# A change to a kernel

A Trainium2 kernel in Tile for eight cores. Each change is traced through the code before it is run; then its result is given, and at the end why.

## The inputs

The reference program's inputs, by name, type and shape, before any split over the cores:

~~~text
L0_attn_a_x: bfloat16 [2, 2048, 256]
L0_attn_a_w_qkv: bfloat16 [256, 768]
L0_attn_a_w_out: bfloat16 [256, 256]
L0_attn_a_pos_bias: bfloat16 [44, 16]
L0_attn_a_scale_embed: bfloat16 [44, 16]
L0_attn_a_if_gain: bfloat16 [16]
L0_attn_b_Wqkv: bfloat16 [256, 768]
L0_attn_b_Wo: bfloat16 [256, 256]
L0_ffn_W1: bfloat16 [8, 1024, 256]
L0_ffn_b1: bfloat16 [8, 1024]
L0_ffn_W2: bfloat16 [8, 256, 1024]
L0_ffn_b2: bfloat16 [8, 256]
~~~

## The kernel

This version passes the check below.

~~~python
import numpy as np
import ml_dtypes
import concourse.bass as bass
from concourse import mybir
BF = mybir.dt.bfloat16
F32 = mybir.dt.float32
AF = mybir.ActivationFunctionType
ALU = mybir.AluOpType
GROUP = [list(range(8))]
DIAG = [128, 96, 384]
EPS = 1e-5
def input_shard_spec():
    w = ("core_a", "core_b", "hbm")
    return {
        "L0_ffn_W1": (w, None, None),
        "L0_ffn_b1": (w, None),
        "L0_ffn_W2": (w, None, None),
        "L0_ffn_b2": (w, None),
    }
def _consts():
    p = np.arange(128)
    c = {}
    c["ident"] = np.eye(128)
    c["hmask"] = (p[:, None] // 16 == np.arange(8)[None, :]).astype(float)
    c["pmask"] = ((p[:, None] // 16) % 2 == np.arange(2)[None, :]).astype(float)
    gs = np.zeros((128, 128))
    gm = np.zeros((128, 2))
    for h in range(16):
        gs[h, p // 16 == h % 8] = 1.0
        gm[h, h // 8] = 1.0
    c["gsel"] = gs
    c["gmask"] = gm
    return c
def _rope():
    inv = 1.0 / 10000.0 ** (np.arange(0, 16, 2, dtype=np.float32) / 16)
    fr = np.outer(np.arange(2048, dtype=np.float32), inv)
    emb = np.concatenate([fr, fr], -1)
    e = np.arange(128) % 16
    tab = np.stack([np.cos(emb).T[e], np.sin(emb).T[e]], 1)
    return tab.reshape(128, 2, 4, 512).transpose(2, 0, 1, 3)
def kernel(tc, ins, outs):
    nc = tc.nc
    bf = ml_dtypes.bfloat16
    cdict = _consts()
    offs, n = {}, 0
    for k, v in cdict.items():
        offs[k] = (n, n + v.shape[1])
        n += v.shape[1]
    cb_dram = nc.inline_tensor(np.concatenate(list(cdict.values()), 1).astype(bf), name="cbf")
    rope_dram = nc.inline_tensor(_rope().astype(bf), name="crope")
    fl = np.ones((8, 128, 2), np.float32)
    for r in (0, 4):
        fl[r, :, 0] = 0.0
        fl[r, :96, 1] = 0.0
    flag_dram = nc.inline_tensor(fl, name="cflag")
    x_d = ins["L0_attn_a_x"].rearrange("b t c -> (b t) c")
    out_d = outs[0].rearrange("b t c -> (b t) c")
    pid = nc.sync.partition_id()
    pidv = nc.vector.partition_id()
    with tc.sbuf_pool(name="per", bufs=1) as per, tc.sbuf_pool(name="wk", bufs=2) as wk, \
            tc.psum_pool(name="psm", bufs=1) as psm, \
            tc.tile_pool(name="dr", bufs=1, space=bass.MemoryType.DRAM) as dr:
        cnt = [0]
        state = {"mm": [6, 7, 0, 1, 2, 3], "i": 0}
        def bank(b, shape, dt=F32):
            cnt[0] += 1
            return psm.tile(shape, dt, name=f"ps{cnt[0]}", offset=2048 * b)
        def mm(shape, dt=F32):
            l = state["mm"]
            state["i"] += 1
            return bank(l[state["i"] % len(l)], shape, dt)
        def AP(t, dims):
            return bass.AP(tensor=t.tensor, offset=t.offset, ap=[list(t.ap[0])] + dims)
        xb = per.tile([128, 7, 256], BF, name="xb")
        hs = nc.s_assert_within((pid * 512 + 3712) & 4095, 0, 3712,
                                skip_runtime_bounds_check_because="a multiple of 512 plus 128, modulo 4096, is at most 3712")
        nc.sync.dma_start(out=xb[:, 0:3, :], in_=x_d[bass.ds(hs, 384), :].rearrange("(n p) c -> p n c", p=128))
        x_own = x_d[bass.ds(pid * 512, 512), :].rearrange("(n p) c -> p n c", p=128)
        nc.sync.dma_start(out=xb[:, 3:4, :], in_=x_own[:, 0:1, :])
        nc.sync.dma_start(out=xb[:, 4:7, :], in_=x_own[:, 1:4, :])
        flg = per.tile([128, 2], F32, name="flg")
        nc.sync.dma_start(out=flg[:], in_=flag_dram[bass.ds(pid, 1), :, :].rearrange("o p c -> (o p) c"))
        cb = per.tile([128, n], BF, name="cb")
        nc.scalar.dma_start(out=cb[:], in_=cb_dram[:, :])
        wa = per.tile([128, 2, 768], BF, name="wa")
        nc.scalar.dma_start(out=wa[:], in_=ins["L0_attn_a_w_qkv"].rearrange("(k p) n -> p k n", p=128))
        sem_in = per.tile([44, 16], BF, name="sem_in")
        nc.scalar.dma_start(out=sem_in[:], in_=ins["L0_attn_a_scale_embed"][:, :])
        pbr = per.tile([1, 704], BF, name="pbr")
        nc.scalar.dma_start(out=pbr[:], in_=ins["L0_attn_a_pos_bias"].rearrange("(o a) b -> o (a b)", o=1))
        gain = per.tile([16, 1], BF, name="gain")
        nc.scalar.dma_start(out=gain[:], in_=ins["L0_attn_a_if_gain"].rearrange("(a b) -> a b", b=1))
        z = wk.tile([128, 2688], BF, name="Ph")
        nc.gpsimd.memset(z[:], 0.0)
        Dm = [dr.tile([128, 2688], BF, name=f"Dm{i}") for i in range(4)]
        Dh = dr.tile([40, 1280], BF, name="Dh")
        nc.sync.dma_start(out=Dh[:, :], in_=z[0:40, 0:1280])
        nc.sync.dma_start(out=Dm[0][:, :], in_=z[:])
        w1 = per.tile([128, 8, 256], BF, name="w1")
        nc.scalar.dma_start(out=w1[:], in_=ins["L0_ffn_W1"].rearrange("g (k p) n -> p (g k) n", p=128))
        w2 = per.tile([128, 2, 1024], BF, name="w2")
        nc.scalar.dma_start(out=w2[:], in_=ins["L0_ffn_W2"].rearrange("g (k p) n -> p (g k) n", p=128))
        wo_raw = per.tile([128, 2, 256], BF, name="wo_raw")
        nc.scalar.dma_start(out=wo_raw[:], in_=ins["L0_attn_a_w_out"].rearrange("(k p) n -> p k n", p=128))
        b1n = per.tile([8, 128], BF, name="b1n")
        nc.sync.dma_start(out=b1n[:], in_=ins["L0_ffn_b1"].rearrange("g (k p) -> (g k) p", p=128))
        b2 = per.tile([1, 256], BF, name="b2")
        nc.sync.dma_start(out=b2[:], in_=ins["L0_ffn_b2"][:, :])
        wbq = per.tile([128, 2, 768], BF, name="wbq")
        nc.scalar.dma_start(out=wbq[:], in_=ins["L0_attn_b_Wqkv"].rearrange("(k p) n -> p k n", p=128))
        tabs = per.tile([128, 2, 512], BF, name="tabs")
        nc.sync.dma_start(out=tabs[:], in_=rope_dram[bass.ds(pid & 3, 1), :, :, :].rearrange("o p s t -> (o p) s t"))
        for i in range(1, 4):
            nc.sync.dma_start(out=Dm[i][:, :], in_=z[:])
        wob = per.tile([128, 2, 256], BF, name="wob")
        nc.scalar.dma_start(out=wob[:], in_=ins["L0_attn_b_Wo"].rearrange("(k p) n -> p k n", p=128))
        def C(k):
            return cb[:, offs[k][0]:offs[k][1]]
        ident = C("ident")
        nhalf = per.tile([128, 8], F32, name="nhalf")
        nc.vector.memset(nhalf[:], -0.5)
        ones1 = per.tile([1, 128], BF, name="ones1")
        nc.vector.memset(ones1[:], 1.0)
        zrow = per.tile([1, 272], BF, name="zrow")
        nc.vector.memset(zrow[:], 0.0)
        kT = per.tile([128, 2, 896], BF, name="kT")
        qe = per.tile([128, 2, 600], BF, name="qe")
        qo = per.tile([128, 2, 600], BF, name="qo")
        for t_ in (qe, qo):
            nc.vector.memset(t_[:, :, 0:40], 0.0)
            nc.vector.memset(t_[:, :, 548:600], 0.0)
        V = per.tile([128, 12, 16, 17], BF, name="V")
        nc.gpsimd.memset(V[:, :, :, 16:17], 1.0)
        pmf = per.tile([128, 2], F32, name="pmf")
        nc.gpsimd.tensor_copy(pmf[:], C("pmask"))
        x1 = per.tile([128, 4, 256], F32, name="x1")
        x2 = per.tile([128, 4, 256], F32, name="x2")
        M = per.tile([128, 2, 256], BF, name="M")
        bM = per.tile([1, 256], BF, name="bM")
        woa = per.tile([128, 2, 256], BF, name="woa")
        def ln_stats(xs, nb, nm):
            st = wk.tile([128, nb, 6], F32, name="st" + nm)
            mv = wk.tile([128, nb, 2], F32, name="mv" + nm)
            for b in range(nb):
                nc.vector.bn_stats(st[:, b, :], xs(b))
            for b in range(nb):
                nc.vector.bn_aggr(mv[:, b, :], st[:, b, :])
            ve = wk.tile([128, nb], F32, name="ve" + nm)
            nc.vector.tensor_scalar(ve[:], mv[:, :, 1], EPS, None, op0=ALU.add)
            rs = wk.tile([128, nb], F32, name="rs" + nm)
            nc.gpsimd.tensor_tensor(rs[:], ve[:], nhalf[:, 0:nb], op=ALU.pow)
            return mv, rs
        def norm_T(x, mv, rs, b, dst, nm, act, bk=None):
            xn = wk.tile([128, 256], BF, name="xn" + nm)
            nc.vector.tensor_scalar(xn[:], x, mv[:, b, 0:1], rs[:, b:b + 1], op0=ALU.subtract, op1=ALU.mult)
            tp = mm([128, 2, 128], BF) if bk is None else bank(bk, [128, 2, 128], BF)
            for k in range(2):
                nc.tensor.transpose(tp[:, k, :], xn[:, 128 * k:128 * k + 128], ident)
            (nc.scalar.copy if act else nc.vector.tensor_copy)(dst, tp[:])
        def ffn_blk(x, dst, nm, bk, act):
            mv, rs = ln_stats(lambda b: x, 1, nm)
            xT_ = wk.tile([128, 2, 128], BF, name="fT" + nm)
            norm_T(x, mv, rs, 0, xT_[:], nm, act, bk)
            ps = bank(bk, [128, 256])
            nc.tensor.matmul(ps[:], lhsT=ones1[:], rhs=bM[:], start=True, stop=False)
            for k in range(2):
                nc.tensor.matmul(ps[:], lhsT=xT_[:, k, :], rhs=M[:, k, :], start=False, stop=(k == 1))
            nc.vector.tensor_tensor(dst, ps[:], x, op=ALU.add)
        def attn_out(src, wo, xres, xdst, nm, bk, act):
            rec = wk.tile([128, 16], F32, name="rec" + nm)
            nc.vector.reciprocal(rec[:], src[:, :, 16])
            at = wk.tile([128, 16, 16], BF, name="at" + nm)
            nc.vector.tensor_tensor(at[:], src[:, :, 0:16], AP(rec[:], [[1, 16], [0, 16]]), op=ALU.mult)
            tp = bank(bk, [128, 2, 128], BF)
            for k in range(2):
                nc.tensor.transpose(tp[:, k, :], at[:, 8 * k:8 * k + 8, :].rearrange("p a b -> p (a b)"), ident)
            aT = wk.tile([128, 2, 128], BF, name="aT" + nm)
            (nc.scalar.copy if act else nc.vector.tensor_copy)(aT[:], tp[:])
            ps = bank(bk, [128, 256])
            for k in range(2):
                nc.tensor.matmul(ps[:], lhsT=aT[:, k, :], rhs=wo[:, k, :], start=(k == 0), stop=(k == 1))
            nc.vector.tensor_tensor(xdst, ps[:], xres, op=ALU.add)
        xT = per.tile([128, 2, 896], BF, name="xT")
        def qproj(a, b):
            for ct in range(2):
                ps = mm([128, 512])
                for k in range(2):
                    nc.tensor.matmul(ps[:, 0:b - a], lhsT=wa[:, k, 128 * ct:128 * ct + 128], rhs=xT[:, k, 384 + a:384 + b], start=(k == 0), stop=(k == 1))
                nc.vector.tensor_copy(qe[:, ct, 40 + a:40 + b], ps[:, 0:b - a])
                nc.scalar.copy(qo[:, ct, 39 + a:39 + b], ps[:, 0:b - a])
        def kproj(a, b):
            for ct in range(2):
                ps = mm([128, 512])
                for k in range(2):
                    nc.tensor.matmul(ps[:, 0:b - a], lhsT=wa[:, k, 256 + 128 * ct:384 + 128 * ct], rhs=xT[:, k, a:b], start=(k == 0), stop=(k == 1))
                nc.scalar.copy(kT[:, ct, a:b], ps[:, 0:b - a])
        def vproj(b):
            a, nt = (128 * b, 128) if b < 7 else ((384 - 96 + 128 * (b - 7), 128) if b < 11 else (344, 40))
            ps = mm([128, 256])
            for k in range(2):
                nc.tensor.matmul(ps[0:nt, :], lhsT=xT[:, k, a:a + nt], rhs=wa[:, k, 512:768], start=(k == 0), stop=(k == 1))
            src = ps[0:nt, :].rearrange("p (h d) -> p h d", d=16)
            if b in (0, 1, 2, 7, 11):
                f = 1 if b == 7 else 0
                nc.scalar.activation(V[0:nt, b, :, 0:16], src, AF.Copy, scale=flg[0:nt, f:f + 1])
            else:
                nc.scalar.copy(V[0:nt, b, :, 0:16], src)
        mvA, rsA = ln_stats(lambda b: xb[:, b, :], 4, "a")
        for b in (3, 2, 1, 0):
            norm_T(xb[:, b, :], mvA, rsA, b, xT[:, :, 128 * b:128 * b + 128], "a", act=True)
        sprep = per.tile([44, 8, 16], BF, name="sprep")
        nc.gpsimd.tensor_copy(sprep[:], AP(sem_in[:], [[0, 8], [1, 16]]))
        seps = mm([128, 64])
        nc.tensor.matmul(seps[:, 0:44], lhsT=sprep[:].rearrange("p a b -> p (a b)"), rhs=ident[0:44, 0:44], start=True, stop=True)
        sew = per.tile([128, 44], F32, name="sew")
        nc.vector.tensor_scalar(sew[:], seps[:, 0:44], 1.0, 0.25, op0=ALU.add, op1=ALU.mult)
        wse = per.tile([128, 44, 8], BF, name="wse")
        nc.gpsimd.tensor_tensor(wse[:], AP(C("hmask"), [[0, 44], [1, 8]]), AP(sew[:], [[1, 44], [0, 8]]), op=ALU.mult)
        for b in (0, 1, 2, 7, 11):
            f = 1 if b == 7 else 0
            nc.gpsimd.tensor_scalar(V[:, b, :, 16], V[:, b, :, 16], flg[:, f:f + 1], None, op0=ALU.mult)
        mvH, rsH = ln_stats(lambda b: xb[:, 4 + b, :], 3, "h")
        for b in range(3):
            norm_T(xb[:, 4 + b, :], mvH, rsH, b, xT[:, :, 512 + 128 * b:640 + 128 * b], "h", act=(b != 0))
        kproj(256, 640)
        qproj(0, 256)
        kproj(0, 256)
        def prep_ffn():
            w2T = wk.tile([128, 8, 256], BF, name="w2T", bufs=1)
            for o8 in range(8):
                tp = mm([128, 2, 128], BF)
                for k in range(2):
                    nc.tensor.transpose(tp[:, k, :], w2[:, k, 128 * o8:128 * o8 + 128], ident)
                nc.scalar.copy(w2T[:, o8, :].rearrange("p (a b) -> p a b", a=2), tp[:])
            b1p = mm([128, 8], BF)
            nc.tensor.transpose(b1p[:], b1n[:], ident[0:8, 0:8])
            b1T = per.tile([128, 8], BF, name="b1T")
            nc.scalar.copy(b1T[:], b1p[:])
            for k in range(2):
                ps = mm([128, 256])
                for o8 in range(8):
                    nc.tensor.matmul(ps[:], lhsT=w1[:, o8, 128 * k:128 * k + 128], rhs=w2T[:, o8, :], start=(o8 == 0), stop=(o8 == 7))
                nc.scalar.copy(M[:, k, :], ps[:])
            ps = mm([1, 256])
            for o8 in range(8):
                nc.tensor.matmul(ps[:], lhsT=b1T[:, o8:o8 + 1], rhs=w2T[:, o8, :], start=(o8 == 0), stop=False)
            nc.tensor.matmul(ps[:], lhsT=ident[0:1, 0:1], rhs=b2[:], start=False, stop=True)
            nc.scalar.copy(bM[:], ps[:])
            grhs = per.tile([16, 2], BF, name="grhs")
            gf = per.tile([16, 1], F32, name="gf")
            nc.gpsimd.tensor_copy(gf[:], gain[:])
            nc.gpsimd.tensor_scalar(grhs[:], C("gmask")[0:16, :], gf[:, 0:1], None, op0=ALU.mult)
            gps = mm([128, 2])
            nc.tensor.matmul(gps[:], lhsT=C("gsel")[0:16, :], rhs=grhs[:], start=True, stop=True)
            gv = per.tile([128, 2], F32, name="gv")
            nc.scalar.copy(gv[:], gps[:])
            for k in range(2):
                nc.scalar.activation(woa[:, k, :], wo_raw[:, k, :], AF.Copy, scale=gv[:, k:k + 1])
        wrot = per.tile([128, 2, 2, 16, 16], BF, name="wrot")
        def prep_wrot():
            for k in range(2):
                src = wbq[:, k, 0:512].rearrange("p (w h d) -> p w h d", d=16, w=2)
                nc.gpsimd.tensor_scalar(wrot[:, k, :, :, 0:8], src[:, :, :, 8:16], -1.0, None, op0=ALU.mult)
                nc.gpsimd.tensor_copy(wrot[:, k, :, :, 8:16], src[:, :, :, 0:8])
        Phs = {}
        Phh = per.tile([40, 80, 16], BF, name="Phh")
        def scores_a(prod, lo, nt, pt, halo):
            for hf, (s0, s1) in enumerate(((0, 32), (32, 44))):
                sc = bank(4 + hf, [128, 512])
                w = 16 * (s1 - s0)
                nc.tensor.matmul(sc[0:nt, 0:w], lhsT=ones1[:, 0:nt], rhs=pbr[:, 16 * s0:16 * s1], start=True, stop=False, skip_group_check=True)
                order = list(range(s0, min(s1, 41), 2)) + list(range(s0 + 1, min(s1, 41), 2)) + list(range(max(s0, 41), s1))
                if halo:
                    order = [sl for sl in order if sl < 41]
                for ct in range(2):
                    for sl in order:
                        c0 = 16 * (sl - s0) + 8 * ct
                        nc.tensor.matmul(sc[0:nt, c0:c0 + 8], lhsT=prod[ct][:, sl, lo:lo + nt], rhs=wse[:, sl, :],
                                         start=False, stop=(ct == 1 and sl == order[-1]), skip_group_check=True)
                nc.scalar.activation(pt[0:nt, 16 * s0:16 * s1], sc[0:nt, 0:w], AF.Exp)
        def skew(dram, pitch, pt, nt, hold):
            sk = bass.AP(tensor=dram.tensor, offset=dram.offset, ap=[[pitch + 16, nt], [1, 656]])
            nc.sync.dma_start(out=sk, in_=pt[0:nt, 0:656])
            nc.sync.dma_start(out=hold[:].rearrange("p t h -> p (t h)"), in_=dram)
        def block_a1(i):
            n0 = 168 if i == 0 else 128
            s_lo = -40 if i == 0 else 128 * i
            prod = [wk.tile([128, 44, 168], BF, name="prod", bufs=3) for _ in range(2)]
            d = n0 - 128
            for ct in range(2):
                for par in range(2):
                    ns = 21 - par
                    qs = (qe, qo)[par][:, ct, s_lo + 40:s_lo + 40 + n0]
                    kk = kT[:, ct, 384 + s_lo:384 + s_lo + n0]
                    pieces = [(nc.vector, 0, 10), (nc.vector, 10, ns)]
                    if ct == 1 and par == 1:
                        pieces = [(nc.vector, 0, 10), (nc.gpsimd, 10, 15), (nc.gpsimd, 15, 20)]
                    for (eng, j0, j1) in pieces:
                        eng.tensor_tensor(prod[ct][:, par + 2 * j0:par + 2 * j1 - 1:2, 0:n0],
                                          bass.AP(tensor=qs.tensor, offset=qs.offset + 2 * j0, ap=[list(qs.ap[0]), [2, j1 - j0], [1, n0]]),
                                          AP(kk, [[0, j1 - j0], [1, n0]]), op=ALU.mult)
                kd = kT[:, ct, 384 + 128 * i - 128:384 + 128 * i]
                qd = qe[:, ct, 40 + 128 * i:168 + 128 * i]
                nc.gpsimd.tensor_tensor(prod[ct][:, 41:43, d:n0], AP(qd, [[0, 2], [1, 128]]), AP(kd, [[32, 2], [1, 128]]), op=ALU.mult)
                nc.gpsimd.tensor_tensor(prod[ct][:, 43, d:n0], qd, kT[:, ct, 128 * i:128 + 128 * i], op=ALU.mult)
            if i == 0:
                pth = wk.tile([40, 704], BF, name="pth")
                scores_a(prod, 0, 40, pth, True)
                skew(Dh[:, :], 1280, pth, 40, Phh)
            pt = wk.tile([128, 704], BF, name="pt")
            scores_a(prod, d, 128, pt, False)
            Phs[i] = wk.tile([128, 168, 16], BF, name="Ph")
            skew(Dm[i][:, :], 2688, pt, 128, Phs[i])
            Wd = wk.tile([128, 3, 16, 17], BF, name="Wd")
            for di in range(3):
                vb = {0: 2, 1: 7, 2: 0}[di] + i
                pp_ = pt[:, 656 + 16 * di:672 + 16 * di]
                nc.gpsimd.tensor_tensor(Wd[:, di], V[:, vb], AP(pp_, [[1, 16], [0, 17]]), op=ALU.mult)
            return Wd
        xg = per.tile([128, 4, 2, 128], BF, name="xg")
        def block_a2(i, Wd):
            bk = 6 + i % 2
            act = i == 0
            o = bank(bk, [128, 16, 17])
            of = o[:].rearrange("p h e -> p (h e)")
            for di in range(3):
                nc.tensor.matmul(of, lhsT=ident, rhs=Wd[:, di].rearrange("p h e -> p (h e)"), start=(di == 0), stop=False, skip_group_check=True)
            for h in range(16):
                if i == 0:
                    nc.tensor.matmul(o[0:40, h, :], lhsT=Phh[:, 40:80, h], rhs=V[0:40, 11, h, :], start=False, stop=False, skip_group_check=True)
                else:
                    nc.tensor.matmul(o[0:40, h, :], lhsT=Phs[i - 1][:, 128:168, h], rhs=V[:, 2 + i, h, :], start=False, stop=False, skip_group_check=True)
            for h in range(16):
                nc.tensor.matmul(o[:, h, :], lhsT=Phs[i][:, 0:128, h], rhs=V[:, 3 + i, h, :], start=False, stop=(h == 15), skip_group_check=True)
            attn_out(o, woa, xb[:, 3 + i, :], x1[:, i, :], "A", bk, act)
            ffn_blk(x1[:, i, :], x2[:, i, :], "f", bk, act)
            mv, rs = ln_stats(lambda b: x2[:, i, :], 1, "g")
            norm_T(x2[:, i, :], mv, rs, 0, xg[:, i], "g", act, bk)
        QM = per.tile([128, 4, 2, 2, 128], BF, name="QM")
        KT = [per.tile([128, 4, 2, 128], BF, name=f"KT{c}") for c in range(4)]
        VB = [per.tile([128, 4, 16, 17], BF, name=f"VB{c}") for c in range(4)]
        for c in range(4):
            nc.gpsimd.memset(VB[c][:, :, :, 16:17], 1.0)
        acc = [per.tile([128, 16, 17], F32, name=f"acc{q}") for q in range(4)]
        accd = set()
        def gather(dst, src):
            with tc.collective(replica_groups=GROUP, shared_outs=[dst[:]], sems=1) as cc:
                (recv,) = cc.sems
                cc.remote_dma_broadcast_einops(dst[:], src, remote_sem=recv, repeat="R p f -> S p R f")
                cc.wait_inc(recv, 16, acquire=[dst[:]])
        def rope(c, w, bk, dst):
            ps = bank(bk, [128, 2, 2, 128])
            for ct in range(2):
                for k in range(2):
                    o_ = 256 * w + 128 * ct
                    nc.tensor.matmul(ps[:, 0, ct, :], lhsT=wbq[:, k, o_:o_ + 128], rhs=xg[:, c, k, :], start=(k == 0), stop=(k == 1))
                for k in range(2):
                    nc.tensor.matmul(ps[:, 1, ct, :], lhsT=wrot[:, k, w, 8 * ct:8 * ct + 8, :].rearrange("p a b -> p (a b)"),
                                     rhs=xg[:, c, k, :], start=(k == 0), stop=(k == 1))
            m_ = wk.tile([128, 2, 2, 128], BF, name="ropem")
            for s in range(2):
                nc.vector.tensor_tensor(m_[:, s], ps[:, s], AP(tabs[:, s, 128 * c:128 * c + 128], [[0, 2], [1, 128]]), op=ALU.mult)
            nc.vector.tensor_tensor(dst, m_[:, 0], m_[:, 1], op=ALU.add)
        def qkv_b(c):
            b0 = 6 + c % 2
            bs = [b0, 0, 1] if c == 0 else [b0, b0, b0]
            kv = wk.tile([128, 512], BF, name="kv")
            rope(c, 1, bs[0], kv[:, 0:256].rearrange("p (a b) -> p a b", a=2))
            ps = bank(bs[1], [128, 256])
            for k in range(2):
                nc.tensor.matmul(ps[:], lhsT=xg[:, c, k, :], rhs=wbq[:, k, 512:768], start=(k == 0), stop=(k == 1))
            (nc.scalar.copy if c == 0 else nc.vector.tensor_copy)(kv[:, 256:512], ps[:])
            every = wk.tile([128, 8, 512], BF, name="every")
            gather(every, kv[:])
            qr = wk.tile([128, 2, 128], BF, name="qr")
            rope(c, 0, bs[2], qr[:])
            for par in range(2):
                nc.vector.tensor_scalar(QM[:, c, :, par, :], qr[:], pmf[:, par:par + 1], None, op0=ALU.mult)
            base = nc.s_assert_within(pidv & 4, 0, 4, skip_runtime_bounds_check_because="only bit 2 is kept")
            nc.vector.tensor_copy(KT[c][:].rearrange("p s a t -> p s (a t)"), every[:, bass.ds(base, 4), 0:256])
            nc.vector.tensor_copy(VB[c][:, :, :, 0:16], every[:, bass.ds(base, 4), 256:512].rearrange("p s (h d) -> p s h d", d=16))
        stn = [0]
        def bpass(q, ks):
            O = bank(4, [128, 16, 17])
            nc.tensor.matmul(O[:].rearrange("p h e -> p (h e)"), lhsT=ones1[:], rhs=zrow[:], start=True, stop=False, skip_group_check=True)
            tiles = [(c, ct, gp, sp) for c in ks for ct in range(2) for gp in range(2) for sp in range(2)]
            pend = []
            def flush(c, ct, gp, sp, pt, last):
                for u in range(2):
                    for s in range(2):
                        for par in range(2):
                            h = 8 * ct + 2 * (2 * gp + u) + par
                            nc.tensor.matmul(O[:, h, :], lhsT=pt[:, u, s, par, :], rhs=VB[c][:, 2 * sp + s, h, :],
                                             start=False, stop=(last and u + s + par == 3), skip_group_check=True)
            for (c, ct, gp, sp) in tiles:
                st = bank(2 * (stn[0] % 2), [128, 2, 2, 2, 128])
                stn[0] += 1
                for s in range(2):
                    for u in range(2):
                        p0 = 32 * (2 * gp + u)
                        nc.tensor.matmul(st[:, u, s], lhsT=KT[c][p0:p0 + 32, 2 * sp + s, ct, :],
                                         rhs=QM[p0:p0 + 32, q, ct], start=True, stop=True)
                pt = wk.tile([128, 2, 2, 2, 128], BF, name="pb", bufs=3)
                nc.scalar.activation(pt[:], st[:], AF.Exp, scale=0.25)
                pend.append((c, ct, gp, sp, pt))
                if len(pend) > 1:
                    flush(*pend.pop(0), False)
            flush(*pend.pop(0), True)
            if q in accd:
                nc.vector.tensor_tensor(acc[q][:], O[:], acc[q][:], op=ALU.add)
            else:
                nc.vector.tensor_copy(acc[q][:], O[:])
                accd.add(q)
        def tail(q):
            bk = 6 + q % 2
            x3 = wk.tile([128, 256], F32, name="x3")
            attn_out(acc[q], wob, x2[:, q, :], x3[:], "B", bk, q == 3)
            fin = wk.tile([128, 256], BF, name="fin")
            ffn_blk(x3[:], fin[:], "t", bk, q == 3)
            ev = wk.tile([128, 8, 256], BF, name="ev")
            gather(ev, fin[:])
            nc.sync.dma_start(out=out_d[:, :].rearrange("(r i p) c -> i p r c", r=8, p=128)[q], in_=ev[:])
        for b in (11, 3, 2, 7, 0):
            vproj(b)
        wds = {}
        wds[0] = block_a1(0)
        prep_ffn()
        kproj(640, 896)
        qproj(256, 512)
        for b in (4, 8, 1, 5, 9, 6, 10):
            vproj(b)
        prep_wrot()
        block_a2(0, wds[0])
        qkv_b(0)
        for i in range(1, 4):
            wds[i] = block_a1(i)
            block_a2(i, wds[i])
            qkv_b(i)
        bpass(0, [0])
        bpass(0, [1])
        bpass(1, [0, 1])
        bpass(0, [2])
        bpass(1, [2])
        bpass(2, [0, 1, 2])
        bpass(0, [3])
        tail(0)
        bpass(1, [3])
        tail(1)
        bpass(2, [3])
        tail(2)
        bpass(3, [0, 1, 2, 3])
        tail(3)
~~~

## The check

Each version is built for the chip and then run in the instruction-level simulator with its race detector on. The run must end, and the outputs must be finite and agree with the reference within bounds. A version can fail by a data race, a semaphore race, a deadlock, NaN or inf, wrong values, a read of memory that it has not written, or a refusal by the build. The simulator fills memory that was never written with NaN and refuses most reads of bytes that still belong to an earlier tile. Tile gives a tile its slot at its first write; tiles of one tag take their slots in the order in which the code first writes them, while other ready work may be reordered; a deadlock over slots is found when the kernel is built.

## Change 1, to the kernel above

~~~diff
--- before.py
+++ after.py
@@ -61,7 +61,7 @@
             tc.psum_pool(name="psm", bufs=1) as psm, \
             tc.tile_pool(name="dr", bufs=1, space=bass.MemoryType.DRAM) as dr:
         cnt = [0]
-        state = {"mm": [6, 7, 0, 1, 2, 3], "i": 0}
+        state = {"mm": [6, 7, 0, 1], "i": 0}
         def bank(b, shape, dt=F32):
             cnt[0] += 1
             return psm.tile(shape, dt, name=f"ps{cnt[0]}", offset=2048 * b)
@@ -264,20 +264,24 @@
                 nc.gpsimd.tensor_copy(wrot[:, k, :, :, 8:16], src[:, :, :, 0:8])
         Phs = {}
         Phh = per.tile([40, 80, 16], BF, name="Phh")
-        def scores_a(prod, lo, nt, pt, halo):
-            for hf, (s0, s1) in enumerate(((0, 32), (32, 44))):
-                sc = bank(4 + hf, [128, 512])
-                w = 16 * (s1 - s0)
-                nc.tensor.matmul(sc[0:nt, 0:w], lhsT=ones1[:, 0:nt], rhs=pbr[:, 16 * s0:16 * s1], start=True, stop=False, skip_group_check=True)
-                order = list(range(s0, min(s1, 41), 2)) + list(range(s0 + 1, min(s1, 41), 2)) + list(range(max(s0, 41), s1))
-                if halo:
-                    order = [sl for sl in order if sl < 41]
-                for ct in range(2):
+        def scores_a(jobs):
+            scs = []
+            for (prod, lo, nt, pt, halo, b0) in jobs:
+                sc = [bank(b0 + hf, [128, 512]) for hf in range(2)]
+                for hf, (s0, s1) in enumerate(((0, 32), (32, 44))):
+                    nc.tensor.matmul(sc[hf][0:nt, 0:16 * (s1 - s0)], lhsT=ones1[:, 0:nt], rhs=pbr[:, 16 * s0:16 * s1], start=True, stop=False, skip_group_check=True)
+                scs.append(sc)
+            for ct in range(2):
+                for (prod, lo, nt, pt, halo, b0), sc in zip(jobs, scs):
+                    order = list(range(0, 41, 2)) + list(range(1, 41, 2)) + ([] if halo else [41, 42, 43])
                     for sl in order:
-                        c0 = 16 * (sl - s0) + 8 * ct
-                        nc.tensor.matmul(sc[0:nt, c0:c0 + 8], lhsT=prod[ct][:, sl, lo:lo + nt], rhs=wse[:, sl, :],
-                                         start=False, stop=(ct == 1 and sl == order[-1]), skip_group_check=True)
-                nc.scalar.activation(pt[0:nt, 16 * s0:16 * s1], sc[0:nt, 0:w], AF.Exp)
+                        hf = sl // 32
+                        c0 = 16 * (sl - 32 * hf) + 8 * ct
+                        nc.tensor.matmul(sc[hf][0:nt, c0:c0 + 8], lhsT=prod[ct][:, sl, lo:lo + nt], rhs=wse[:, sl, :],
+                                         start=False, stop=(ct == 1 and sl == (31, order[-1])[hf]), skip_group_check=True)
+                    if ct == 1:
+                        nc.scalar.activation(pt[0:nt, 0:512], sc[0][0:nt, :], AF.Exp)
+                        nc.scalar.activation(pt[0:nt, 512:704], sc[1][0:nt, 0:192], AF.Exp)
         def skew(dram, pitch, pt, nt, hold):
             sk = bass.AP(tensor=dram.tensor, offset=dram.offset, ap=[[pitch + 16, nt], [1, 656]])
             nc.sync.dma_start(out=sk, in_=pt[0:nt, 0:656])
@@ -294,7 +298,7 @@
                     kk = kT[:, ct, 384 + s_lo:384 + s_lo + n0]
                     pieces = [(nc.vector, 0, 10), (nc.vector, 10, ns)]
                     if ct == 1 and par == 1:
-                        pieces = [(nc.vector, 0, 10), (nc.gpsimd, 10, 15), (nc.gpsimd, 15, 20)]
+                        pieces = [(nc.vector, 0, 10), (nc.vector, 10, 15), (nc.gpsimd, 15, 20)] if i == 0 else [(nc.vector, 0, 10), (nc.gpsimd, 10, 15), (nc.gpsimd, 15, 20)]
                     for (eng, j0, j1) in pieces:
                         eng.tensor_tensor(prod[ct][:, par + 2 * j0:par + 2 * j1 - 1:2, 0:n0],
                                           bass.AP(tensor=qs.tensor, offset=qs.offset + 2 * j0, ap=[list(qs.ap[0]), [2, j1 - j0], [1, n0]]),
@@ -303,12 +307,14 @@
                 qd = qe[:, ct, 40 + 128 * i:168 + 128 * i]
                 nc.gpsimd.tensor_tensor(prod[ct][:, 41:43, d:n0], AP(qd, [[0, 2], [1, 128]]), AP(kd, [[32, 2], [1, 128]]), op=ALU.mult)
                 nc.gpsimd.tensor_tensor(prod[ct][:, 43, d:n0], qd, kT[:, ct, 128 * i:128 + 128 * i], op=ALU.mult)
+            pt = wk.tile([128, 704], BF, name="pt")
+            jobs = [(prod, d, 128, pt, False, 4)]
             if i == 0:
                 pth = wk.tile([40, 704], BF, name="pth")
-                scores_a(prod, 0, 40, pth, True)
+                jobs.insert(0, (prod, 0, 40, pth, True, 2))
+            scores_a(jobs)
+            if i == 0:
                 skew(Dh[:, :], 1280, pth, 40, Phh)
-            pt = wk.tile([128, 704], BF, name="pt")
-            scores_a(prod, d, 128, pt, False)
             Phs[i] = wk.tile([128, 168, 16], BF, name="Ph")
             skew(Dm[i][:, :], 2688, pt, 128, Phs[i])
             Wd = wk.tile([128, 3, 16, 17], BF, name="Wd")
@@ -420,13 +426,13 @@
             ev = wk.tile([128, 8, 256], BF, name="ev")
             gather(ev, fin[:])
             nc.sync.dma_start(out=out_d[:, :].rearrange("(r i p) c -> i p r c", r=8, p=128)[q], in_=ev[:])
+        wds = {}
+        wds[0] = block_a1(0)
+        kproj(640, 896)
+        qproj(256, 512)
         for b in (11, 3, 2, 7, 0):
             vproj(b)
-        wds = {}
-        wds[0] = block_a1(0)
         prep_ffn()
-        kproj(640, 896)
-        qproj(256, 512)
         for b in (4, 8, 1, 5, 9, 6, 10):
             vproj(b)
         prep_wrot()
~~~

### Trace

1. Hunks, in the diff's order.
   - `state["mm"]` shrinks to `[6, 7, 0, 1]`; banks 2 and 3 leave the rotation of `mm()`.
   - `scores_a` takes a list of jobs with a base bank `b0` each. It opens all banks with the bias matmul, then runs the slots with `ct` outermost, and issues two exponentials per job at `ct == 1`.
   - For `i == 0`, `ct == 1`, `par == 1`, piece (10, 15) goes from gpsimd to vector.
   - `pt` is declared before `pth`. The jobs are halo (banks 2, 3, only at `i == 0`) and main (banks 4, 5). `skew(Dh...)` follows both.
   - In the top-level order, `block_a1(0)`, `kproj(640, 896)` and `qproj(256, 512)` now precede `vproj` of (11, 3, 2, 7, 0), and `prep_ffn` follows those.

2. Bank rotation. Are banks 2 and 3 free for the halo job? The remaining explicit users are `bank(2 * (stn[0] % 2), [128, 2, 2, 2, 128])` in `bpass`. Each such tile is 1024 fp32, 4 KiB, so it covers banks 0-1 or 2-3. These are first written after all of the blocks. `mm()` now picks only from 6, 7, 0 and 1, `qkv_b` uses 6, 7, 0 and 1, and `bpass` holds `O` in 4. The halo banks have no other holder at that time.

3. Accumulation flags, i = 0. Bias matmuls come first: halo bank 2 columns 0:512 on 40 partitions, bank 3 columns 0:192, main banks 4 and 5 likewise on 128 partitions. Each has `start=True` in its own bank, and no later matmul in those banks has it. The Trainium skill's PSUM page says a `first_mm` matmul clears only the bits of its own bank and quadrants. Four groups open at once in four different banks therefore do not clear one another. Every slot matmul adds onto bias columns whose bit is set.

4. Slot columns and stops. `sl = 0`: hf 0, c0 = 0 + 8·ct. `sl = 31`: hf 0, c0 = 496 + 8·ct, ending at 512 for ct = 1. `sl = 32`: hf 1, c0 = 0. `sl = 43`: hf 1, c0 = 176 + 8, ending at 192. The order is evens 0..40, odds 1..39, then 41..43. The last slot in hf 0 is 31, which matches the literal. The last in hf 1 is 43 for the main job and 39 for the halo, which matches `order[-1]`. The exponentials read columns 0:512 and 0:192, all covered by the bias matmul, the halo's slots 41..43 included. Does an exponential of the halo come too soon? It is issued after the `ct == 1` slots of the halo, so the sums are complete.

5. Product pieces. With `par = 1`, piece (0, 10) writes slots 1..19, piece (10, 15) slots 21..29 by vector, and piece (15, 20) the slice 31:40:2, slots 31..39 by gpsimd. The slots are disjoint and complete. All operands are SBUF bf16 with the same starting partition 0, so the two SBUF inputs start in the same quadrant. The engine change is legal for both.

6. Tags. `pt` and `pth` are separate tags, so swapping the declarations does not change which slot either gets. `prod` has three buffers: block 0 takes two, block 1 one more and then a freed one. Both are first written in `ct` order, and the matmuls of block 0 read both without depending on block 1. No cycle arises. `Phs[0]` still takes the second `Ph` slot after `z`.

7. Does the early `block_a1(0)` read only values that exist? Its `kT` columns: `kk` covers 344..511, `kd` with `[32, 2]` covers 256..415, and the third covers 0..127. `kproj(256, 640)` and `kproj(0, 256)` come before and fill 0..639. `qe` is read over columns 0..207: 0..39 by the memset, 40..295 by `qproj(0, 256)`. `qo` is written from 39 to 294 and below that by the memset. These close on `qproj(0, 256)`.

8. The same question for `V`, since the `vproj` calls moved behind. `block_a1` ends with `vb = {0: 2, 1: 7, 2: 0}[di] + i` and `nc.gpsimd.tensor_tensor(Wd[:, di], V[:, vb], ...)`. No hunk removes these lines; the hunk's context ends at the `Wd = wk.tile` line before them. For i = 0 the operands are `V[:, 2]`, `V[:, 7]` and `V[:, 0]`, each [128, 16, 17], columns 0:17 of every head.

9. Who writes those bytes earlier? `nc.gpsimd.memset(V[:, :, :, 16:17], 1.0)` writes column 16 only, and the `flg` loop rewrites `V[:, b, :, 16]`. Columns 0:16 are written solely by `vproj`: `nc.scalar.activation(V[0:nt, b, :, 0:16], ...)` and `nc.scalar.copy(...)`. The first `vproj` calls are now `for b in (11, 3, 2, 7, 0)` after `wds[0] = block_a1(0)`. Before the change, blocks 2, 7 and 0 were filled before that call.

10. Could the dependency tracking put the write first? Dependencies follow the order in which the code traces the accesses. The read of `V[:, 2]` is traced before the `vproj(2)` write, so the pair becomes a write-after-read and `vproj(2)` is held until the read is done. The reordering of ready work cannot cross that edge. So on every schedule the multiply reads 16 of 17 columns of each head with nothing in them.

11. Consequence. `V` is a single-buffer tile of `per`, with no earlier tenant in the printed code, so its unwritten columns are never-written memory, which the simulator fills with NaN. The multiply gives NaN in `Wd[:, 0:3]`, and `block_a2(0)` feeds it through the `ident` matmul into `o`. If the read were let through, NaN would spread into x1, the K and V of all cores, and the output.

12. Blocks 1 to 3. `wds[1]` reads V blocks 3, 8 and 1, written by `vproj` before the loop; likewise 4, 9, 2 and 5, 10, 3. Only block 0 is hit. `block_a2(0)` reads `V[0:40, 11]` and `V[:, 3]` after their `vproj`. `prep_ffn` results are first used in `block_a2(0)`, after it.

13. Weighing. The PSUM rearrangement, flags, column indices and tags hold. The moved call makes the `V` multiply of block 0 read columns 0:16 of blocks 2, 7 and 0 before any write, on every schedule. The forecast is a failure by reading memory never written; NaN downstream is the same fault seen later.

Verdict before the run: it reads memory that it has not written, or goes out of bounds (chance of passing: 3 in 100).

### Result

The version read memory that it had not written, or went out of bounds.

~~~text
concourse.bass_interp.WorkerFailure: Worker process crashed during simulation: 1 (exit code 1), 2 (exit code 1), 3 (exit code 1), 4 (exit code 1), 5 (exit code 1), 6 (exit code 1), 7 (exit code 1), 8 (exit code 1)
Worker 1 raised RuntimeError: Attempt to read data for sbuf tensor V_166 (id: 28) accessed memory that's partially uninitialized
(The other workers' errors are in this exception's `raised`, and on stderr.)
~~~

## Trying a fix

Steps 8 to 10 found it: the read refused on `V_166` (id 28), likely `V`, is block 0's `Wd` multiply, traced before `vproj` of 2, 7 and 0. The repair must defer only that multiply, so that the scores of `block_a1(0)` keep their early place.

~~~diff
--- before.py
+++ after.py
@@ -318,4 +318,6 @@
             Phs[i] = wk.tile([128, 168, 16], BF, name="Ph")
             skew(Dm[i][:, :], 2688, pt, 128, Phs[i])
+            return pt
+        def diag_w(i, pt):
             Wd = wk.tile([128, 3, 16, 17], BF, name="Wd")
             for di in range(3):
@@ -433,4 +435,5 @@
         for b in (11, 3, 2, 7, 0):
             vproj(b)
+        wds[0] = diag_w(0, wds[0])
         prep_ffn()
         for b in (4, 8, 1, 5, 9, 6, 10):
@@ -440,5 +443,5 @@
         qkv_b(0)
         for i in range(1, 4):
-            wds[i] = block_a1(i)
+            wds[i] = diag_w(i, block_a1(i))
             block_a2(i, wds[i])
             qkv_b(i)
~~~

All 17 columns of `V` blocks 0, 2 and 7 are written before `diag_w(0, ...)` reads them. Blocks 1 to 3 keep their order. `pt[0]` lives longer, but `pt` has two buffers and its last reader still precedes `block_a1(1)`, so no slot cycle arises and no space is added. The remaining risk is a fault in the four-bank scores that the crash hid; their flags, columns and `stop` slots check out. Chance of passing: 92 in 100.

The patched version passed the check.

The pass confirms that no read meets unwritten columns of `V` and bears out the four-bank scores; the patched version was not run on a chip. The patch cures the fault, adds no order beyond writer before reader, and gives up no part of the change. The try's "must defer only that multiply" is too strong: `vproj` of 2, 7 and 0 traced inside `block_a1`, just before the multiply, would also come before the read.

## Why change 1 failed

Tile builds its dependencies from the order in which the code traces the accesses, so a read traced before the first write of its bytes can never be given that write. In the passing kernel the five `vproj` calls stood ahead of `block_a1(0)` and protected the multiply at its end.

A chip would be harmed too (not run): `Wd` would be built from whatever SBUF held and added into the attention sum through the `ident` matmul, giving wrong outputs.

The trace in hindsight. The forecast was right, and steps 8 to 10 decided it; they hold. So do the column ranges of step 7: for i = 0 `kd` starts at 256 and is read in runs of 128 columns, 256..383 and 288..415, and the last run of `qe` starts at column 40 and is 168 long, to 207.

The result settles the question of step 10: the read comes before the write. The simulator refused it outright, so the NaN of step 11 was never seen. The bank sharing, flags and columns of steps 2 to 4 are borne out by the patched version, which keeps them.

To carry over. When calls are moved past each other at top level, list every tile that the moved function reads, down to its last lines outside the diff, and check that each column read has a writer traced earlier; a partial memset counts only for the columns that it writes.
